# A change to a kernel

A Trainium2 kernel in Tile for eight cores. Each change is traced through the code before it is run; then its result is given, and at the end why.

## The kernel

This version passes the check below.

~~~python
import numpy as np
import ml_dtypes
import concourse.bass as bass
from concourse import mybir
F32 = mybir.dt.float32
BF16 = mybir.dt.bfloat16
F16 = mybir.dt.float16
ALU = mybir.AluOpType
ACTF = mybir.ActivationFunctionType
AX = mybir.AxisListType
HALF = 374
KT = 125
TT = 126
H = 8
D = 64
def input_shard_spec():
    return {}
def _consts():
    a = np.zeros((128, 256), np.float32)
    for col in range(256):
        j = col if col < 127 else col - 1
        if col == 127:
            a[127, col] = -1.0
            continue
        rights = 0
        while j > 0:
            parent = (j - 1) // 2
            right = j == 2 * parent + 2
            a[parent, col] = 1.0 if right else -1.0
            rights += int(right)
            j = parent
        a[127, col] = -float(rights)
    sel = np.zeros((128, 4, 8), np.float32)
    for two in range(2):
        for p in range(4):
            sel[64 * two:64 * two + 64, p, 2 * p + two] = 1.0
    return np.concatenate([np.eye(128, dtype=np.float32), a, sel.reshape(128, 32)], 1).astype(ml_dtypes.bfloat16)
def kernel(tc, ins, outs):
    nc = tc.nc
    V, S, G, T, SP = nc.vector, nc.scalar, nc.gpsimd, nc.tensor, nc.sync
    out = outs[0]
    const_d = nc.inline_tensor(_consts(), name="const_c")
    x = ins["x"][:, :, :].rearrange("b n c -> (b n) c")
    def two_blocks(name, width):
        ap = ins[name][:]
        return bass.AP(ap.tensor, ap.offset, [[width, 128], [127 * width, 2], [1, width]])
    def sv(v, lo, hi):
        return v.with_bounds(min_val=lo, max_val=hi)
    with (
        tc.sbuf_pool(name="w", bufs=1) as W,
        tc.sbuf_pool(name="work", bufs=2) as K,
        tc.psum_pool(name="small", bufs=2) as PS,
    ):
        big = tc.psum_pool(name="big", bufs=3)
        PB = big.__enter__()
        const = W.tile([128, 416], BF16, name="const")
        ident = const[:, 0:128]
        tree = const[:, 128:384]
        xq = W.tile([128, 2, 128], BF16, name="xq")
        xk = W.tile([128, 128], BF16, name="xk")
        xv = W.tile([128, 128], BF16, name="xv")
        xo = W.tile([128, 384], BF16, name="xo")
        kern = W.tile([128, 3, D], BF16, name="kern")
        wq = W.tile([65, 1536], BF16, name="wq")
        bn = W.tile([128, 4, D], BF16, name="bn")
        b0 = W.tile([128, D], BF16, name="b0")
        w0 = W.tile([128, 4, 2, D], BF16, name="w0")
        w1 = W.tile([128, 2, 65], BF16, name="w1")
        w2 = W.tile([128, 2, 4096], BF16, name="w2")
        b2 = W.tile([128, 2, D], BF16, name="b2")
        ET = mybir.EngineType
        eps = W.tile([128, 3], F32, name="eps")
        V.memset(eps[:, 0:1], 1e-3)
        V.memset(eps[:, 1:2], 1e-5)
        V.memset(eps[:, 2:3], float(np.log(4.0)))
        V.memset(xo[96:128, 128:384], 0.0)
        def offsets(pid):
            b, c7 = pid // 2, pid // 7
            q_off = sv(2 - b % 3, 0, 2)
            k_off = sv(2 - (pid * 2 + 1) % 3, 0, 2)
            v_off = sv(4 - (pid * 2 + 2) % 3 - c7 * 3, 0, 4)
            return q_off, k_off, v_off
        inv4 = W.tile([128, D], F32, name="inv4")
        with tc.manual_schedule(engines={ET.Activation}):
            S.dma_start(out=bn[:, 0, :], in_=ins["L0_tok_moving_var"][None, :].to_broadcast([128, D]))
            S.dma_start(out=const[:], in_=const_d[:, :])
            S.dma_start(out=kern[:], in_=ins["L0_tok_kernel"].rearrange("k c o -> c k o"))
            S.preload_act_table_set("natural_log_exp_and_others")
            offs_s = offsets(S.partition_id())
            S.activation(inv4[:], bn[:, 0, :], ACTF.Ln, bias=eps[:, 0:1])
            S.activation(inv4[:], inv4[:], ACTF.Exp, bias=eps[:, 2:3], scale=-0.5)
        with tc.manual_schedule(engines={ET.Pool}):
            for i, n in ((1, "L0_tok_bias"), (2, "L0_tok_moving_mean"), (3, "L0_tok_beta")):
                G.dma_start(out=bn[:, i, :], in_=ins[n][None, :].to_broadcast([128, D]))
            G.dma_start(out=wq[:64, :], in_=ins["L0_attn_Wqkv"][:, :])
            G.dma_start(out=wq[64:65, :], in_=ins["L0_attn_bqkv"][None, :])
            gpid = G.partition_id()
            d_off = sv((gpid % 2) * HALF + 2, 2, 376)
        offs_v = offsets(V.partition_id())
        with tc.manual_schedule(engines={ET.SP}):
            pid = SP.partition_id()
            b = pid // 2
            row_q = sv(b * 249 + (b // 3) * 3, 0, 750)
            row_k = sv((pid * HALF + 2992) // 3 + (pid // 4) * 2 + 2, 999, 1874)
            row_v = sv((pid * HALF + 5984) // 3 + ((pid + 6) // 8) * 2 + 4 - pid // 7, 1998, 2872)
            row_o = sv(pid * HALF + b * 2, 0, 2624)
            SP.dma_start(out=xq[:126, :, :], in_=x[bass.ds(row_q, 252), :].rearrange("(g p) c -> p g c", p=126))
            SP.dma_start(out=xk[:, :], in_=x[bass.ds(row_k, 128), :])
            SP.dma_start(out=xv[:, :], in_=x[bass.ds(row_v, 128), :])
            SP.dma_start(out=xo[0:125, :], in_=x[bass.ds(row_o, 375), :].rearrange("(p c) n -> p (c n)", c=3))
            SP.dma_start(out=xo[125:126, 0:128], in_=x[bass.ds(row_o + 375, 1), :])
            w0v = ins["L0_attn_W0"].rearrange("(d p two) o -> two d p o", p=4, two=2)
            for two in range(2):
                SP.dma_start(out=w0[64 * two:64 * two + 64, :, two, :], in_=w0v[two])
            SP.dma_start(out=b0[:], in_=ins["L0_attn_b0"][None, :].to_broadcast([128, D]))
            SP.dma_start(out=w1[:, :, 0:64], in_=two_blocks("L0_ffn_w1s", 64))
            SP.dma_start(out=w1[:, :, 64:65], in_=two_blocks("L0_ffn_b1s", 1))
            SP.dma_start(out=b2[:], in_=two_blocks("L0_ffn_b2s", 64))
            w2f = ins["L0_ffn_w2s"].rearrange("n d o -> n (d o)")
            for part in range(2):
                for blk in range(2):
                    SP.dma_start(out=w2[:, blk, 2048 * part:2048 * part + 2048], in_=w2f[127 * blk:127 * blk + 128, 2048 * part:2048 * part + 2048])
        shift = W.tile([128, D], F32, name="shift")
        ks = W.tile([128, 3, D], BF16, name="ks")
        ksi = W.tile([128, 3, D], F16, name="ksi")
        V.tensor_scalar(ks[:], kern[:], 0.0, 0.5, ALU.is_ge, ALU.subtract)
        V.tensor_tensor(ksi[:], ks[:], inv4[:, None, :].to_broadcast([128, 3, D]), ALU.mult)
        V.tensor_tensor(shift[:], bn[:, 1, :], bn[:, 2, :], ALU.subtract)
        V.tensor_tensor(shift[:], shift[:], inv4[:], ALU.mult)
        V.scalar_tensor_tensor(shift[:], shift[:], 0.25, bn[:, 3, :], ALU.mult, ALU.add)
        shift16 = W.tile([1, D], F16, name="shift16")
        V.tensor_copy(shift16[:], shift[0:1, :])
        lnT = W.tile([65, 4, 128], F16, name="lnT")
        ones = W.tile([1, 128], F16, name="ones")
        V.memset(ones[:], 1.0)
        V.memset(lnT[64:65, :, :], 1.0)
        ident16 = W.tile([128, 128], F16, name="ident16")
        V.tensor_copy(ident16[:], ident)
        wr = [W.tile([65, 512], BF16, name=f"wr{c}") for c in range(3)]
        for c in range(3):
            dst = wr[c][:].rearrange("j (h d) -> j d h", h=8)
            src = wq[:, c * 512:c * 512 + 512].rearrange("j (d h) -> j d h", h=8)
            if c == 2:
                G.tensor_copy(dst, src)
            else:
                S.copy(dst, src)
        xsA = W.tile([128, 512], BF16, name="xsA")
        V.memset(xsA[:, 252:256], 0.5)
        ln = [W.tile([128, D], F16, name=f"ln{i}") for i in range(4)]
        st = W.tile([128, 4, 6], F32, name="st")
        mv = W.tile([128, 4, 2], F32, name="mv")
        rs = W.tile([128, 4], F32, name="rs")
        nmr = W.tile([128, 4], F32, name="nmr")
        def tokens(srcs, col, groups, cvs, pool, tag):
            tp = pool.tile([128, 256], BF16, name="tp", tag=tag)
            at = 0
            for s in srcs:
                n = s.shape[0]
                T.transpose(tp[:, at:at + n], s, ident[:n, :n])
                at += n
            V.tensor_scalar(xsA[:, col:col + at], tp[:, 0:at], 0.0, 0.5, ALU.is_ge, ALU.subtract)
            for i, first in groups:
                for k in range(3):
                    T.matmul(cvs[:TT, i, :], lhsT=xsA[:, first + k:first + k + TT], rhs=ksi[:, k, :], start=k == 0, stop=False)
                T.matmul(cvs[:TT, i, :], lhsT=ones[:, :TT], rhs=shift16[:], start=False, stop=True)
        def normalize(lo, hi, cvs):
            for i in range(lo, hi):
                V.bn_stats(st[:TT, i, :], cvs[:TT, i, :])
            for i in range(lo, hi):
                V.bn_aggr(mv[:TT, i, :], st[:TT, i, :])
            S.activation(rs[:TT, lo:hi], mv[:TT, lo:hi, 1], ACTF.Ln, bias=eps[:TT, 1:2])
            S.activation(rs[:TT, lo:hi], rs[:TT, lo:hi], ACTF.Exp, scale=-0.5)
            V.scalar_tensor_tensor(nmr[:TT, lo:hi], mv[:TT, lo:hi, 0], -1.0, rs[:TT, lo:hi], ALU.mult, ALU.mult)
            for i in range(lo, hi):
                if i % 2 == 0:
                    V.tensor_scalar(ln[i][:TT, :], cvs[:TT, i, :], mv[:TT, i, 0:1], rs[:TT, i:i + 1], ALU.subtract, ALU.mult)
                else:
                    S.activation(ln[i][:TT, :], cvs[:TT, i, :], ACTF.Identity, bias=nmr[:TT, i:i + 1], scale=rs[:TT, i:i + 1])
            lp = PS.tile([64, 4, 128], F16, name="lp", tag="s")
            for i in range(lo, hi):
                T.transpose(lp[:, i, :TT], ln[i][:TT, :], ident16[:TT, :TT])
            V.tensor_copy(lnT[:64, lo:hi, :TT], lp[:, lo:hi, :TT])
        cv = PB.tile([128, 4, D], F32, name="cv", tag="b")
        tokens([xq[:126, 0, :], xq[:126, 1, :]], 0, ((0, 0), (1, 125)), cv, PS, "s")
        tokens([xk[:, :]], 256, ((2, 256),), cv, PS, "s")
        normalize(0, 3, cv)
        z2T = [W.tile([65, n, 128], F16, name=f"z2T{n}") for n in (2, 1)]
        for t in z2T:
            G.memset(t[:, :, :], 1.0)
        qT = W.tile([128, 4, 768], F16, name="qT")
        kT = W.tile([128, 4, 392], F16, name="kT")
        vT = W.tile([128, 4, 384], F16, name="vT")
        G.memset(qT[:, :, 744:768], 0.0)
        G.memset(vT[:, :, 372:384], 0.0)
        G.memset(kT[:, :, 376:392], 0.0)
        G.memset(w0[0:64, :, 1, :], 0.0)
        G.memset(w0[64:128, :, 0, :], 0.0)
        mhalf = W.tile([128, 1], F32, name="mhalf")
        G.memset(mhalf[:], -0.5)
        sel = W.tile([128, 4, 8], F16, name="sel")
        G.tensor_copy(sel[:], const[:, 384:416].rearrange("q (p h) -> q p h", p=4))
        shift_b0 = W.tile([128, D], F32, name="shift_b0")
        G.tensor_tensor(shift_b0[:], shift[:], b0[:], ALU.add)
        xsO = W.tile([128, 3, TT], BF16, name="xsO")
        def interleaved(t, p, off, n):
            return t[:, p, bass.ds(off, 3 * n)].rearrange("p (t c) -> p c t", c=3)
        def project(dst, c, p, rhs):
            T.matmul(dst, lhsT=wr[c][:, 128 * p:128 * p + 128], rhs=rhs, start=True, stop=True)
        def q_ab(p, qp):
            V.tensor_scalar(interleaved(qT, p, offs_v[0], 250)[:, 0:2, :], qp, 0.125, None, ALU.mult)
        def q_c(p, qp):
            S.mul(interleaved(qT, p, offs_s[0], 250)[:, 2, :], qp, 0.125)
        def q_all(p, qp):
            V.tensor_scalar(interleaved(qT, p, offs_v[0], 250), qp, 0.125, None, ALU.mult)
        def qk_proj(p):
            qa = PS.tile([128, 2, 250], F32, name="qa", tag="s")
            kp = PS.tile([128, 3, TT], F32, name="kp", tag="s")
            for c in range(2):
                project(qa[:, c, :], c, p, lnT[:, 0:2, :125])
            for c in range(3):
                project(kp[:, c, :], c, p, lnT[:, 2, :TT])
            yield
            q_ab(p, qa[:])
            S.copy(interleaved(kT, p, offs_s[1], TT), kp[:])
            qc = PS.tile([128, 250], F32, name="qc", tag="s")
            project(qc[:], 2, p, lnT[:, 0:2, :125])
            yield
            q_c(p, qc[:])
        def v_tokens():
            tp = PS.tile([128, 128], BF16, name="tpv", tag="s")
            T.transpose(tp[:], xv[:, :], ident)
            yield
            V.tensor_scalar(xsA[:, 384:512], tp[:], 0.0, 0.5, ALU.is_ge, ALU.subtract)
            cvv = PS.tile([128, D], F32, name="cvv", tag="s")
            for k in range(3):
                T.matmul(cvv[:TT, :], lhsT=xsA[:, 384 + k:384 + k + TT], rhs=ksi[:, k, :], start=k == 0, stop=False)
            T.matmul(cvv[:TT, :], lhsT=ones[:, :TT], rhs=shift16[:], start=False, stop=True)
            yield
            V.bn_stats(st[:TT, 3, :], cvv[:TT, :])
            yield
            V.bn_aggr(mv[:TT, 3, :], st[:TT, 3, :])
            S.activation(rs[:TT, 3:4], mv[:TT, 3, 1:2], ACTF.Ln, bias=eps[:TT, 1:2])
            S.activation(rs[:TT, 3:4], rs[:TT, 3:4], ACTF.Exp, scale=-0.5)
            yield
            V.tensor_scalar(ln[3][:TT, :], cvv[:TT, :], mv[:TT, 3, 0:1], rs[:TT, 3:4], ALU.subtract, ALU.mult)
            lpv = PS.tile([64, 128], F16, name="lpv", tag="s")
            T.transpose(lpv[:, :TT], ln[3][:TT, :], ident16[:TT, :TT])
            yield
            V.tensor_copy(lnT[:64, 3, :TT], lpv[:, :TT])
        def v_proj(p):
            vp = PS.tile([128, 3, TT], F32, name="vp", tag="s")
            for c in range(3):
                project(vp[:, c, :], c, p, lnT[:, 3, :TT])
            yield
            if p % 2 == 0:
                V.tensor_copy(interleaved(vT, p, offs_v[2], TT), vp[:])
            else:
                S.copy(interleaved(vT, p, offs_s[2], TT), vp[:])
        hb = W.tile([128, 3, D], F32, name="hb")
        def own_tokens():
            op = PS.tile([128, 3, 128], BF16, name="op", tag="s")
            for c in range(3):
                T.transpose(op[:, c, :TT], xo[:TT, 128 * c:128 * c + 128], ident[:TT, :TT])
            yield
            V.tensor_scalar(xsO[:], op[:, :, :TT], 0.0, 0.5, ALU.is_ge, ALU.subtract)
            oc = PS.tile([128, 3, D], F32, name="oc", tag="s")
            for c in range(3):
                for k in range(3):
                    m, cc = (c + k) // 3, (c + k) % 3
                    T.matmul(oc[:KT, c, :], lhsT=xsO[:, cc, m:m + KT], rhs=ks[:, k, :], start=k == 0, stop=k == 2)
            yield
            V.tensor_tensor(hb[:KT], oc[:KT], inv4[:KT, None, :].to_broadcast([KT, 3, D]), ALU.mult)
            G.tensor_tensor(hb[:KT], hb[:KT], shift_b0[:KT, None, :].to_broadcast([KT, 3, D]), ALU.add)
        w1T = W.tile([65, 2, 128], BF16, name="w1T")
        def tree_weights():
            wp = PS.tile([65, 2, 128], BF16, name="wp", tag="s")
            for blk in range(2):
                T.transpose(wp[:, blk, :], w1[:, blk, :], ident)
            yield
            S.copy(w1T[:], wp[:])
            G.memset(w1T[:64, 0, 127:128], 0.0)
            G.memset(w1T[64:65, 0, 127:128], 1.0)
        Gt = W.tile([128, 3, H, D], F16, name="Gt")
        nm = W.tile([128, 3, H], F32, name="nm")
        sm = W.tile([128, 3, H], F32, name="sm")
        dg = W.tile([128, 3, H], F32, name="dg")
        def g_tile(c):
            gp = PS.tile([128, 512], F32, name="gp", tag="s")
            for p in range(4):
                T.matmul(gp[:KT, 128 * p:128 * p + 128], lhsT=vT[:, p, 4 + c:4 + c + 373:3], rhs=w0[:, p, :, :].rearrange("q t o -> q (t o)"), start=True, stop=True)
            yield
            (S.copy if c == 1 else V.tensor_copy)(Gt[:KT, c].rearrange("p h o -> p (h o)"), gp[:KT, :])
        def diag_products(prods):
            for c in range(3):
                prods[c] = K.tile([128, 4, 128], F16, name="prod", bufs=3)
                qd = qT[:, :, bass.ds(d_off + c, 375)].rearrange("p h (t c) -> p h t c", c=3)[:, :, :, 0]
                G.tensor_tensor(prods[c][:, :, :KT], kT[:, :, 2 + c:2 + c + 373:3], qd, ALU.mult)
            yield
        def diag(prods):
            dq = PS.tile([128, 3, H], F32, name="dq", tag="s")
            for c in range(3):
                for p in range(4):
                    T.matmul(dq[:KT, c, :], lhsT=prods[c][:, p, :KT], rhs=sel[:, p, :], start=p == 0, stop=p == 3)
            yield
            V.tensor_copy(dg[:KT], dq[:KT])
        sps = {}
        def scores(u):
            c, h = divmod(u, H)
            p, p0 = h // 2, 64 * (h % 2)
            sp = sps[u] = PB.tile([128, 2, 512], F32, name="sp", tag="b")
            for s in range(2):
                T.matmul(sp[:, s, :374], lhsT=kT[p0:p0 + 64, p, 2 + c:2 + c + 382:3], rhs=qT[p0:p0 + 64, p, 2 + 374 * s:376 + 374 * s], start=True, stop=True)
        def softmax(u):
            c, h = divmod(u, H)
            sp = sps.pop(u)
            V.tensor_reduce(nm[:KT, c, h:h + 1], sp[:KT, :, :374], axis=AX.XY, op=ALU.max, negate=True)
            junk = K.tile([128, 2, 374], BF16, name="junk")
            S.activation(junk[:KT], sp[:KT, :, :374], ACTF.Exp, bias=nm[:KT, c, h:h + 1], accum_out=sm[:KT, c, h:h + 1])
        ew = W.tile([128, 3, H], F32, name="ew")
        rw = W.tile([128, 3, H], F32, name="rw")
        aw = W.tile([128, 3, H], F32, name="aw")
        gm = W.tile([128, 3, H, D], F16, name="gm")
        h2 = W.tile([128, 3, D], F32, name="h2")
        z2 = W.tile([128, 3, D], F16, name="z2")
        st2 = W.tile([128, 3, 6], F32, name="st2")
        mv2 = W.tile([128, 3, 2], F32, name="mv2")
        rs2 = W.tile([128, 3], F32, name="rs2")
        hps = {}
        def weigh_1(c, lo, hi):
            V.tensor_tensor(ew[:KT, c, lo:hi], dg[:KT, c, lo:hi], nm[:KT, c, lo:hi], ALU.add)
            V.reciprocal(rw[:KT, c, lo:hi], sm[:KT, c, lo:hi])
            S.activation(ew[:KT, c, lo:hi], ew[:KT, c, lo:hi], ACTF.Exp)
        def weigh_2(c, lo, hi, eng):
            V.tensor_tensor(aw[:KT, c, lo:hi], ew[:KT, c, lo:hi], rw[:KT, c, lo:hi], ALU.mult)
            eng.tensor_tensor(gm[:KT, c, lo:hi, :], Gt[:KT, c, lo:hi, :], aw[:KT, c, lo:hi, None].to_broadcast([KT, hi - lo, D]), ALU.mult)
        def mix(c, lo, hi):
            if lo == 0:
                hps[c] = PS.tile([128, D], F32, name="hp", tag="s")
            for h in range(lo, hi):
                T.matmul(hps[c][:], lhsT=ident16[:KT, :], rhs=gm[:KT, c, h, :], start=h == 0, stop=h == H - 1)
        def add_h(c):
            V.tensor_tensor(h2[:KT, c, :], hps.pop(c)[:KT, :], hb[:KT, c, :], ALU.add)
        def norm_stats(cs):
            for c in cs:
                V.bn_stats(st2[:KT, c, :], h2[:KT, c, :])
            for c in cs:
                V.bn_aggr(mv2[:KT, c, :], st2[:KT, c, :])
            lo, hi = cs[0], cs[-1] + 1
            G.tensor_scalar(rs2[:KT, lo:hi], mv2[:KT, lo:hi, 1], 1e-5, None, ALU.add)
            G.tensor_tensor(rs2[:KT, lo:hi], rs2[:KT, lo:hi], mhalf[:KT, 0:1].to_broadcast([KT, hi - lo]), ALU.pow)
        def norm_apply(cs):
            for c in cs:
                V.tensor_scalar(z2[:KT, c, :], h2[:KT, c, :], mv2[:KT, c, 0:1], rs2[:KT, c:c + 1], ALU.subtract, ALU.mult)
            zp = PS.tile([64, 2, 128], F16, name="zp", tag="s")
            for i, c in enumerate(cs):
                T.transpose(zp[:, i, :KT], z2[:KT, c, :], ident16[:KT, :KT])
            return zp
        class Paths:
            def __init__(self, n):
                self.n = n
                self.zT = z2T[0] if n == 2 else z2T[1]
                self.al = W.tile([128, 2, n, 128], F32, name=f"al{n}")
                self.g = W.tile([128, n, 128], BF16, name=f"g{n}")
                self.pw = W.tile([128, 2, n, 128], BF16, name=f"pw{n}")
            def copy(self, zp):
                V.tensor_copy(self.zT[:64, :, :KT], zp[:, 0:self.n, :KT])
            def logits(self):
                self.lg = PS.tile([128, 2, self.n, 128], F32, name="lg", tag="s")
                for blk in range(2):
                    T.matmul(self.lg[:, blk], lhsT=w1T[:, blk, :], rhs=self.zT[:], start=True, stop=True)
            def turns(self):
                V.tensor_scalar(self.g[:], self.lg[:, 0], 0.0, None, ALU.is_gt)
                S.activation(self.al[:], self.lg[:], ACTF.Abs)
            def tree(self):
                self.cp = PS.tile([128, 2, self.n, 128], F32, name="cp", tag="s")
                for blk in range(2):
                    T.matmul(self.cp[:, blk], lhsT=tree[:, 128 * blk:128 * blk + 128], rhs=self.g[:], start=True, stop=True)
            def gelu(self, i):
                S.activation(self.al[:, :, i], self.al[:, :, i], ACTF.Gelu)
            def weights(self, i):
                V.scalar_tensor_tensor(self.pw[:, :, i], self.cp[:, :, i], -0.5, self.al[:, :, i], ALU.is_ge, ALU.mult)
        pws, accs, wes, sums = {}, {}, {}, {}
        def leaf_weights(c, q):
            pw = pws[c]
            wes[c, q] = [PW.tile([128, 512], F32, name="we", tag="we") for _ in range(2)]
            for s in (1, 0):
                for blk in range(2):
                    T.matmul(wes[c, q][s][:], lhsT=pw[:, blk, :], rhs=w2[:, blk, 1024 * q + 512 * s:1024 * q + 512 * s + 512], start=blk == 0, stop=blk == 1)
        def leaf_scale(c, q):
            we = wes.pop((c, q))
            zzs = []
            for s in (1, 0):
                zz = K.tile([128, 8, D], BF16, name=f"zz{s}", bufs=4)
                src = we[s][:KT, :].rearrange("p (d o) -> p d o", d=8)
                d0 = 16 * q + 8 * s
                xb = z2[:KT, c, d0:d0 + 8, None].to_broadcast([KT, 8, D])
                if s == 1:
                    ev = K.tile([128, 8, D], BF16, name="ev", bufs=3)
                    S.copy(ev[:KT], src)
                    G.tensor_tensor(zz[:KT], ev[:KT], xb, ALU.mult)
                else:
                    V.tensor_tensor(zz[:KT], src, xb, ALU.mult)
                zzs.insert(0, zz)
            sums[c, q] = zzs
        def leaf_add(c, q):
            if (c, q) == (2, 3):
                sums[c, q] = [sums.pop((c, 2))] + sums[c, q]
                return
            a, b_ = sums[c, q]
            V.tensor_tensor(a[:KT], a[:KT], b_[:KT], ALU.add)
            sums[c, q] = a
            if q % 2 == 1:
                prev = sums.pop((c, q - 1))
                V.tensor_tensor(a[:KT], a[:KT], prev[:KT], ALU.add)
                sums[c, q] = [a]
        def leaf_sum(c, q):
            if q % 2 == 0:
                return
            if q == 1:
                accs[c] = PS.tile([128, D], F32, name="acc", tag="s")
                for blk in range(2):
                    T.matmul(accs[c][:], lhsT=pws[c][:, blk, :], rhs=b2[:, blk, :], start=blk == 0, stop=False)
            parts = sums.pop((c, q))
            for i, zz in enumerate(parts):
                for dd in range(8):
                    T.matmul(accs[c][:], lhsT=ident[:KT, :], rhs=zz[:KT, dd, :], start=False, stop=q == 3 and i == len(parts) - 1 and dd == 7)
        grp = [list(range(8))]
        mine = [W.tile([128, n, D], BF16, name=f"mine{n}") for n in (2, 1)]
        every = [W.tile([128, 8, n, D], BF16, name=f"every{n}") for n in (2, 1)]
        for t in mine:
            G.memset(t[96:128, :, :], 0.0)
        oap = out[:, :, :]
        def send(i, first, rows):
            n = 2 - i
            with tc.collective(replica_groups=grp, shared_outs=[every[i][:]], sems=1) as cc:
                (recv,) = cc.sems
                cc.remote_dma_broadcast_einops(every[i][:].rearrange("p r c o -> p r (c o)"), mine[i][:].rearrange("p c o -> p (c o)"), remote_sem=recv, repeat="R p f -> S p R f")
                cc.wait_inc(recv, 16, acquire=[every[i][:]])
            SP.dma_start(out=bass.AP(oap.tensor, oap.offset + first * D, [[3 * D, rows], [HALF * D, 8], [1, n * D]]), in_=every[i][:rows].rearrange("p r c o -> p r (c o)"))
        prods = {}
        fibers = {4: [v_tokens(), diag_products(prods)], 10: [diag(prods)], 2: [qk_proj(3)], 16: [own_tokens()]}
        for p in range(4):
            fibers.setdefault(9 + p, []).append(v_proj(p))
        for c in range(3):
            fibers.setdefault(13 + c, []).append(g_tile(c))
        fibers.setdefault(6, []).append(tree_weights())
        pa, pb = Paths(2), Paths(1)
        def late():
            weigh_1(slice(0, 2), 0, 8)
            yield
            weigh_2(0, 0, 8, G)
            yield
            weigh_2(1, 0, 8, G)
            mix(0, 0, 8)
            yield
            add_h(0)
            mix(1, 0, 8)
            yield
            add_h(1)
            norm_stats([0, 1])
            yield
            yield
            zp = norm_apply([0, 1])
            yield
            pa.copy(zp)
            pa.logits()
            weigh_1(2, 0, 6)
        with tc.manual_schedule(engines={ET.PE, ET.Activation, ET.DVE}):
            qps = [PB.tile([128, 4, 256], F32, name="qp", tag="b") for _ in range(2)]
            kps = [PS.tile([128, 3, TT], F32, name="kp", tag="s") for _ in range(2)]
            def first(p):
                for c in range(3):
                    project(qps[p][:, c, 0:250], c, p, lnT[:, 0:2, :125])
                yield
                for c in range(3):
                    project(kps[p][:, c, :], c, p, lnT[:, 2, :TT])
                yield
            f0, f1 = first(0), first(1)
            next(f0)
            next(f0)
            q_all(0, qps[0][:, 0:3, 0:250])
            S.copy(interleaved(kT, 0, offs_s[1], TT), kps[0][:])
            next(f1)
            scores(0)
            next(f1)
            scores(1)
            q_all(1, qps[1][:, 0:3, 0:250])
            S.copy(interleaved(kT, 1, offs_s[1], TT), kps[1][:])
            live = [qk_proj(2)]
            next(live[0])
            fibers[16].append(late())
            for u in range(24):
                softmax(u)
                live += fibers.get(u, [])
                live = [f for f in live if next(f, 0) is None]
                if u + 2 < 24:
                    scores(u + 2)
            assert not live, live
        big.__exit__(None, None, None)
        with tc.psum_pool(name="leaf", bufs=6) as PW, tc.manual_schedule(engines={ET.PE, ET.Activation, ET.DVE}):
            warm = PW.tile([128, 512], F32, name="warm", tag="we")
            for n in range(8):
                T.matmul(warm[:], lhsT=ident, rhs=w2[:, 0, 512 * n:512 * n + 512], start=True, stop=True)
            pa.turns()
            weigh_1(2, 6, 8)
            weigh_2(2, 0, 6, G)
            pa.tree()
            mix(2, 0, 6)
            weigh_2(2, 6, 8, V)
            mix(2, 6, 8)
            pa.gelu(0)
            pa.gelu(1)
            add_h(2)
            norm_stats([2])
            pa.weights(0)
            pa.weights(1)
            pws[0], pws[1], pws[2] = pa.pw[:, :, 0], pa.pw[:, :, 1], pb.pw[:, :, 0]
            units = [(c, q) for c in range(3) for q in range(4)]
            leaf_weights(*units[0])
            zp = norm_apply([2])
            for u in units[1:3]:
                leaf_weights(*u)
            for n, u in enumerate(units):
                leaf_scale(*u)
                if n == 0:
                    pb.copy(zp)
                    pb.logits()
                if n == 1:
                    pb.turns()
                    pb.tree()
                if n == 2:
                    pb.gelu(0)
                    pb.weights(0)
                if n + 3 < len(units):
                    leaf_weights(*units[n + 3])
                if n > 0:
                    leaf_add(*units[n - 1])
                    leaf_sum(*units[n - 1])
                    c, q = units[n - 1]
                    if q == 3:
                        V.tensor_tensor(mine[0][:KT, c, :], accs[c][:KT, :], h2[:KT, c, :], ALU.add)
                if n == 8:
                    send(0, 0, 125)
            leaf_add(2, 3)
            leaf_sum(2, 3)
            V.tensor_tensor(mine[1][:KT, 0, :], accs[2][:KT, :], h2[:KT, 2, :], ALU.add)
        send(1, 2, 124)
~~~

## The check

Each version is built for the chip and then run in the instruction-level simulator with its race detector on. The run must end, and the outputs must be finite and agree with the reference within bounds. A version can fail by a data race, a semaphore race, a deadlock, NaN or inf, wrong values, a read of memory that it has not written, or a refusal by the build. The simulator fills memory that was never written with NaN and refuses most reads of bytes that still belong to an earlier tile. Tile gives a tile its slot at its first write; tiles of one tag take their slots in the order in which the code first writes them, while other ready work may be reordered; a deadlock over slots is found when the kernel is built. The race detector takes semaphore waits and drains, with what follows from them, as order. Queue order serves between TensorE's matmuls and transposes, except in the row-tile case below; on another engine it does not order a compute instruction's write after an earlier compute instruction's read, whatever the distance. It also counts as data races, when nothing orders them, two engines on one PSUM bank and 32-partition quadrant, reads included; two matmuls from different row tiles of one tiling mode into one bank and quadrant; and two Pool instructions in which different Q7 cores both read or both write the same 16 partitions, the cores being counted from each operand's start partition. A wait on an engine's compute instruction covers its earlier compute instructions. Most reads of SBUF or PSUM bytes last written under another tensor's name are refused, padding included.

## Change 1, to the kernel above

~~~diff
--- before.py
+++ after.py
@@ -76,26 +76,24 @@
         V.memset(xo[96:128, 128:384], 0.0)
         def offsets(pid):
             b, c7 = pid // 2, pid // 7
-            q_off = sv(2 - b % 3, 0, 2)
+            q_off = (sv(4 - b % 3, 2, 4), sv(2 - b % 3, 0, 2))
             k_off = sv(2 - (pid * 2 + 1) % 3, 0, 2)
             v_off = sv(4 - (pid * 2 + 2) % 3 - c7 * 3, 0, 4)
             return q_off, k_off, v_off
         inv4 = W.tile([128, D], F32, name="inv4")
         with tc.manual_schedule(engines={ET.Activation}):
+            S.preload_act_table_set("natural_log_exp_and_others")
             S.dma_start(out=bn[:, 0, :], in_=ins["L0_tok_moving_var"][None, :].to_broadcast([128, D]))
             S.dma_start(out=const[:], in_=const_d[:, :])
             S.dma_start(out=kern[:], in_=ins["L0_tok_kernel"].rearrange("k c o -> c k o"))
-            S.preload_act_table_set("natural_log_exp_and_others")
             offs_s = offsets(S.partition_id())
-            S.activation(inv4[:], bn[:, 0, :], ACTF.Ln, bias=eps[:, 0:1])
-            S.activation(inv4[:], inv4[:], ACTF.Exp, bias=eps[:, 2:3], scale=-0.5)
+            S.dma_start(out=wq[:64, :], in_=ins["L0_attn_Wqkv"][:, :])
         with tc.manual_schedule(engines={ET.Pool}):
             for i, n in ((1, "L0_tok_bias"), (2, "L0_tok_moving_mean"), (3, "L0_tok_beta")):
                 G.dma_start(out=bn[:, i, :], in_=ins[n][None, :].to_broadcast([128, D]))
-            G.dma_start(out=wq[:64, :], in_=ins["L0_attn_Wqkv"][:, :])
             G.dma_start(out=wq[64:65, :], in_=ins["L0_attn_bqkv"][None, :])
             gpid = G.partition_id()
-            d_off = sv((gpid % 2) * HALF + 2, 2, 376)
+            half = sv(gpid % 2, 0, 1)
         offs_v = offsets(V.partition_id())
         with tc.manual_schedule(engines={ET.SP}):
             pid = SP.partition_id()
@@ -121,78 +119,79 @@
                 for blk in range(2):
                     SP.dma_start(out=w2[:, blk, 2048 * part:2048 * part + 2048], in_=w2f[127 * blk:127 * blk + 128, 2048 * part:2048 * part + 2048])
         shift = W.tile([128, D], F32, name="shift")
+        shift16 = W.tile([1, D], F16, name="shift16")
         ks = W.tile([128, 3, D], BF16, name="ks")
         ksi = W.tile([128, 3, D], F16, name="ksi")
-        V.tensor_scalar(ks[:], kern[:], 0.0, 0.5, ALU.is_ge, ALU.subtract)
-        V.tensor_tensor(ksi[:], ks[:], inv4[:, None, :].to_broadcast([128, 3, D]), ALU.mult)
-        V.tensor_tensor(shift[:], bn[:, 1, :], bn[:, 2, :], ALU.subtract)
-        V.tensor_tensor(shift[:], shift[:], inv4[:], ALU.mult)
-        V.scalar_tensor_tensor(shift[:], shift[:], 0.25, bn[:, 3, :], ALU.mult, ALU.add)
-        shift16 = W.tile([1, D], F16, name="shift16")
-        V.tensor_copy(shift16[:], shift[0:1, :])
         lnT = W.tile([65, 4, 128], F16, name="lnT")
         ones = W.tile([1, 128], F16, name="ones")
-        V.memset(ones[:], 1.0)
-        V.memset(lnT[64:65, :, :], 1.0)
         ident16 = W.tile([128, 128], F16, name="ident16")
-        V.tensor_copy(ident16[:], ident)
         wr = [W.tile([65, 512], BF16, name=f"wr{c}") for c in range(3)]
-        for c in range(3):
-            dst = wr[c][:].rearrange("j (h d) -> j d h", h=8)
-            src = wq[:, c * 512:c * 512 + 512].rearrange("j (d h) -> j d h", h=8)
-            if c == 2:
-                G.tensor_copy(dst, src)
-            else:
-                S.copy(dst, src)
         xsA = W.tile([128, 512], BF16, name="xsA")
-        V.memset(xsA[:, 252:256], 0.5)
         ln = [W.tile([128, D], F16, name=f"ln{i}") for i in range(4)]
         st = W.tile([128, 4, 6], F32, name="st")
         mv = W.tile([128, 4, 2], F32, name="mv")
         rs = W.tile([128, 4], F32, name="rs")
         nmr = W.tile([128, 4], F32, name="nmr")
-        def tokens(srcs, col, groups, cvs, pool, tag):
-            tp = pool.tile([128, 256], BF16, name="tp", tag=tag)
-            at = 0
-            for s in srcs:
-                n = s.shape[0]
-                T.transpose(tp[:, at:at + n], s, ident[:n, :n])
-                at += n
-            V.tensor_scalar(xsA[:, col:col + at], tp[:, 0:at], 0.0, 0.5, ALU.is_ge, ALU.subtract)
-            for i, first in groups:
+        def reorder(eng_copy, c):
+            eng_copy(wr[c][:].rearrange("j (h d) -> j d h", h=8), wq[:, c * 512:c * 512 + 512].rearrange("j (d h) -> j d h", h=8))
+        def conv(cv, first, k):
+            T.matmul(cv[:TT, 0:D], lhsT=xsA[:, first + k:first + k + TT], rhs=ksi[:, k, :], start=k == 0, stop=False)
+        def conv_shift(cv):
+            T.matmul(cv[:TT, 0:D], lhsT=ones[:, :TT], rhs=shift16[:], start=False, stop=True)
+        with tc.manual_schedule(engines={ET.DVE, ET.Activation, ET.PE}):
+            V.memset(lnT[64:65, :, :], 1.0)
+            V.memset(ones[:], 1.0)
+            V.tensor_copy(ident16[:], ident)
+            V.tensor_scalar(ks[:], kern[:], 0.0, 0.5, ALU.is_ge, ALU.subtract)
+            S.activation(inv4[:], bn[:, 0, :], ACTF.Ln, bias=eps[:, 0:1])
+            S.activation(inv4[:], inv4[:], ACTF.Exp, bias=eps[:, 2:3], scale=-0.5)
+            V.tensor_tensor(ksi[:], ks[:], inv4[:, None, :].to_broadcast([128, 3, D]), ALU.mult)
+            tp = PS.tile([128, 256], BF16, name="tp", tag="s")
+            T.transpose(tp[:, 0:126], xq[:126, 0, :], ident[:126, :126])
+            T.transpose(tp[:, 126:252], xq[:126, 1, :], ident[:126, :126])
+            V.tensor_scalar(xsA[:, 0:252], tp[:, 0:252], 0.0, 0.5, ALU.is_ge, ALU.subtract)
+            tpk = PS.tile([128, 128], BF16, name="tpk", tag="s")
+            T.transpose(tpk[:], xk[:, :], ident)
+            V.tensor_scalar(xsA[:, 256:384], tpk[:], 0.0, 0.5, ALU.is_ge, ALU.subtract)
+            V.tensor_tensor(shift[:], bn[:, 1, :], bn[:, 2, :], ALU.subtract)
+            V.tensor_tensor(shift[:], shift[:], inv4[:], ALU.mult)
+            V.scalar_tensor_tensor(shift16[:], shift[0:1, :], 0.25, bn[0:1, 3, :], ALU.mult, ALU.add)
+            cvs = [PB.tile([128, 512], F32, name="cv", tag="b") for _ in range(3)]
+            for i, start in enumerate((0, 124, 256)):
                 for k in range(3):
-                    T.matmul(cvs[:TT, i, :], lhsT=xsA[:, first + k:first + k + TT], rhs=ksi[:, k, :], start=k == 0, stop=False)
-                T.matmul(cvs[:TT, i, :], lhsT=ones[:, :TT], rhs=shift16[:], start=False, stop=True)
-        def normalize(lo, hi, cvs):
-            for i in range(lo, hi):
-                V.bn_stats(st[:TT, i, :], cvs[:TT, i, :])
-            for i in range(lo, hi):
+                    conv(cvs[i], start, k)
+            for i in range(3):
+                conv_shift(cvs[i])
+            reorder(S.copy, 0)
+            for i in range(3):
+                V.bn_stats(st[:TT, i, :], cvs[i][:TT, 0:D])
+            for i in range(3):
                 V.bn_aggr(mv[:TT, i, :], st[:TT, i, :])
-            S.activation(rs[:TT, lo:hi], mv[:TT, lo:hi, 1], ACTF.Ln, bias=eps[:TT, 1:2])
-            S.activation(rs[:TT, lo:hi], rs[:TT, lo:hi], ACTF.Exp, scale=-0.5)
-            V.scalar_tensor_tensor(nmr[:TT, lo:hi], mv[:TT, lo:hi, 0], -1.0, rs[:TT, lo:hi], ALU.mult, ALU.mult)
-            for i in range(lo, hi):
-                if i % 2 == 0:
-                    V.tensor_scalar(ln[i][:TT, :], cvs[:TT, i, :], mv[:TT, i, 0:1], rs[:TT, i:i + 1], ALU.subtract, ALU.mult)
-                else:
-                    S.activation(ln[i][:TT, :], cvs[:TT, i, :], ACTF.Identity, bias=nmr[:TT, i:i + 1], scale=rs[:TT, i:i + 1])
+            S.activation(rs[:TT, 0:3], mv[:TT, 0:3, 1], ACTF.Ln, bias=eps[:TT, 1:2])
+            S.activation(rs[:TT, 0:3], rs[:TT, 0:3], ACTF.Exp, scale=-0.5)
+            reorder(V.tensor_copy, 1)
+            V.scalar_tensor_tensor(nmr[:TT, 1:2], mv[:TT, 1:2, 0], -1.0, rs[:TT, 1:2], ALU.mult, ALU.mult)
+            V.tensor_scalar(ln[2][:TT, :], cvs[2][:TT, 0:D], mv[:TT, 2, 0:1], rs[:TT, 2:3], ALU.subtract, ALU.mult)
+            S.activation(ln[1][:TT, :], cvs[1][:TT, 0:D], ACTF.Identity, bias=nmr[:TT, 1:2], scale=rs[:TT, 1:2])
+            V.tensor_scalar(ln[0][:TT, :], cvs[0][:TT, 0:D], mv[:TT, 0, 0:1], rs[:TT, 0:1], ALU.subtract, ALU.mult)
+            reorder(S.copy, 2)
             lp = PS.tile([64, 4, 128], F16, name="lp", tag="s")
-            for i in range(lo, hi):
+            for i in (2, 1, 0):
                 T.transpose(lp[:, i, :TT], ln[i][:TT, :], ident16[:TT, :TT])
-            V.tensor_copy(lnT[:64, lo:hi, :TT], lp[:, lo:hi, :TT])
-        cv = PB.tile([128, 4, D], F32, name="cv", tag="b")
-        tokens([xq[:126, 0, :], xq[:126, 1, :]], 0, ((0, 0), (1, 125)), cv, PS, "s")
-        tokens([xk[:, :]], 256, ((2, 256),), cv, PS, "s")
-        normalize(0, 3, cv)
+            V.tensor_copy(lnT[:64, 0:3, :TT], lp[:, 0:3, :TT])
         z2T = [W.tile([65, n, 128], F16, name=f"z2T{n}") for n in (2, 1)]
         for t in z2T:
             G.memset(t[:, :, :], 1.0)
-        qT = W.tile([128, 4, 768], F16, name="qT")
+        qT = W.tile([128, 2, 4, 392], F16, name="qT")
         kT = W.tile([128, 4, 392], F16, name="kT")
+        kz = W.tile([128, 2, 4, 392], F16, name="kz")
         vT = W.tile([128, 4, 384], F16, name="vT")
-        G.memset(qT[:, :, 744:768], 0.0)
+        G.memset(qT[:, :, :, 376:392], 0.0)
         G.memset(vT[:, :, 372:384], 0.0)
         G.memset(kT[:, :, 376:392], 0.0)
+        G.memset(kz[:, :, :, 376:392], 0.0)
+        G.memset(kz[64:128, 0, :, 0:376], 0.0)
+        G.memset(kz[0:64, 1, :, 0:376], 0.0)
         G.memset(w0[0:64, :, 1, :], 0.0)
         G.memset(w0[64:128, :, 0, :], 0.0)
         mhalf = W.tile([128, 1], F32, name="mhalf")
@@ -200,32 +199,43 @@
         sel = W.tile([128, 4, 8], F16, name="sel")
         G.tensor_copy(sel[:], const[:, 384:416].rearrange("q (p h) -> q p h", p=4))
         shift_b0 = W.tile([128, D], F32, name="shift_b0")
-        G.tensor_tensor(shift_b0[:], shift[:], b0[:], ALU.add)
+        G.tensor_scalar(shift_b0[:], shift[:], 0.25, None, ALU.mult)
+        G.tensor_tensor(shift_b0[:], shift_b0[:], bn[:, 3, :], ALU.add)
+        G.tensor_tensor(shift_b0[:], shift_b0[:], b0[:], ALU.add)
         xsO = W.tile([128, 3, TT], BF16, name="xsO")
         def interleaved(t, p, off, n):
             return t[:, p, bass.ds(off, 3 * n)].rearrange("p (t c) -> p c t", c=3)
         def project(dst, c, p, rhs):
             T.matmul(dst, lhsT=wr[c][:, 128 * p:128 * p + 128], rhs=rhs, start=True, stop=True)
-        def q_ab(p, qp):
-            V.tensor_scalar(interleaved(qT, p, offs_v[0], 250)[:, 0:2, :], qp, 0.125, None, ALU.mult)
-        def q_c(p, qp):
-            S.mul(interleaved(qT, p, offs_s[0], 250)[:, 2, :], qp, 0.125)
-        def q_all(p, qp):
-            V.tensor_scalar(interleaved(qT, p, offs_v[0], 250), qp, 0.125, None, ALU.mult)
+        def q_proj(p, i, pool, tag):
+            qp = pool.tile([128, 3, TT], F32, name="qp", tag=tag)
+            for c in range(3):
+                project(qp[:, c, :], c, p, lnT[:, i, :TT])
+            return qp
+        def k_proj(p, pool, tag):
+            kp = pool.tile([128, 3, TT], F32, name="kp", tag=tag)
+            for c in range(3):
+                project(kp[:, c, :], c, p, lnT[:, 2, :TT])
+            return kp
+        def q_store(p, i, qp):
+            if i == 0:
+                V.tensor_scalar(interleaved(qT[:, 0], p, offs_v[0][0], TT), qp[:], 0.125, None, ALU.mult)
+            else:
+                S.mul(interleaved(qT[:, 1], p, offs_s[0][1], TT), qp[:], 0.125)
+        def k_store(p, kp):
+            S.copy(interleaved(kT, p, offs_s[1], TT), kp[:])
+            for two in range(2):
+                p0 = 64 * two
+                G.tensor_copy(kz[p0:p0 + 64, two, p, 2:378], kT[p0:p0 + 64, p, 2:378])
         def qk_proj(p):
-            qa = PS.tile([128, 2, 250], F32, name="qa", tag="s")
-            kp = PS.tile([128, 3, TT], F32, name="kp", tag="s")
-            for c in range(2):
-                project(qa[:, c, :], c, p, lnT[:, 0:2, :125])
-            for c in range(3):
-                project(kp[:, c, :], c, p, lnT[:, 2, :TT])
-            yield
-            q_ab(p, qa[:])
-            S.copy(interleaved(kT, p, offs_s[1], TT), kp[:])
-            qc = PS.tile([128, 250], F32, name="qc", tag="s")
-            project(qc[:], 2, p, lnT[:, 0:2, :125])
-            yield
-            q_c(p, qc[:])
+            kp = k_proj(p, PS, "s")
+            qa = q_proj(p, 0, PS, "s")
+            yield
+            k_store(p, kp)
+            q_store(p, 0, qa)
+            qb = q_proj(p, 1, PS, "s")
+            yield
+            q_store(p, 1, qb)
         def v_tokens():
             tp = PS.tile([128, 128], BF16, name="tpv", tag="s")
             T.transpose(tp[:], xv[:, :], ident)
@@ -233,8 +243,8 @@
             V.tensor_scalar(xsA[:, 384:512], tp[:], 0.0, 0.5, ALU.is_ge, ALU.subtract)
             cvv = PS.tile([128, D], F32, name="cvv", tag="s")
             for k in range(3):
-                T.matmul(cvv[:TT, :], lhsT=xsA[:, 384 + k:384 + k + TT], rhs=ksi[:, k, :], start=k == 0, stop=False)
-            T.matmul(cvv[:TT, :], lhsT=ones[:, :TT], rhs=shift16[:], start=False, stop=True)
+                conv(cvv, 384, k)
+            conv_shift(cvv)
             yield
             V.bn_stats(st[:TT, 3, :], cvv[:TT, :])
             yield
@@ -293,7 +303,7 @@
         def diag_products(prods):
             for c in range(3):
                 prods[c] = K.tile([128, 4, 128], F16, name="prod", bufs=3)
-                qd = qT[:, :, bass.ds(d_off + c, 375)].rearrange("p h (t c) -> p h t c", c=3)[:, :, :, 0]
+                qd = qT[:, bass.ds(half, 1), :, 4 + c:4 + c + 373:3][:, 0]
                 G.tensor_tensor(prods[c][:, :, :KT], kT[:, :, 2 + c:2 + c + 373:3], qd, ALU.mult)
             yield
         def diag(prods):
@@ -306,10 +316,10 @@
         sps = {}
         def scores(u):
             c, h = divmod(u, H)
-            p, p0 = h // 2, 64 * (h % 2)
+            p = h // 2
             sp = sps[u] = PB.tile([128, 2, 512], F32, name="sp", tag="b")
             for s in range(2):
-                T.matmul(sp[:, s, :374], lhsT=kT[p0:p0 + 64, p, 2 + c:2 + c + 382:3], rhs=qT[p0:p0 + 64, p, 2 + 374 * s:376 + 374 * s], start=True, stop=True)
+                T.matmul(sp[:, s, :374], lhsT=kz[:, h % 2, p, 2 + c:2 + c + 382:3], rhs=qT[:, s, p, 4:378], start=True, stop=True)
         def softmax(u):
             c, h = divmod(u, H)
             sp = sps.pop(u)
@@ -466,26 +476,24 @@
             pa.logits()
             weigh_1(2, 0, 6)
         with tc.manual_schedule(engines={ET.PE, ET.Activation, ET.DVE}):
-            qps = [PB.tile([128, 4, 256], F32, name="qp", tag="b") for _ in range(2)]
-            kps = [PS.tile([128, 3, TT], F32, name="kp", tag="s") for _ in range(2)]
-            def first(p):
-                for c in range(3):
-                    project(qps[p][:, c, 0:250], c, p, lnT[:, 0:2, :125])
-                yield
-                for c in range(3):
-                    project(kps[p][:, c, :], c, p, lnT[:, 2, :TT])
-                yield
-            f0, f1 = first(0), first(1)
-            next(f0)
-            next(f0)
-            q_all(0, qps[0][:, 0:3, 0:250])
-            S.copy(interleaved(kT, 0, offs_s[1], TT), kps[0][:])
-            next(f1)
+            kp0 = k_proj(0, PS, "s")
+            qp0 = [q_proj(0, i, PB, "b") for i in range(2)]
+            kp1 = k_proj(1, PS, "s")
+            for two, copy, offs in ((0, V.tensor_copy, offs_v), (1, S.copy, offs_s)):
+                p0 = 64 * two
+                copy(interleaved(kz[p0:p0 + 64, two], 0, offs[1], TT), kp0[p0:p0 + 64])
+            for i in range(2):
+                q_store(0, i, qp0[i])
+            qp1 = q_proj(1, 0, PS, "s")
             scores(0)
-            next(f1)
+            k_store(1, kp1)
+            q_store(1, 0, qp1)
+            qp1 = q_proj(1, 1, PS, "s")
             scores(1)
-            q_all(1, qps[1][:, 0:3, 0:250])
-            S.copy(interleaved(kT, 1, offs_s[1], TT), kps[1][:])
+            q_store(1, 1, qp1)
+            for two in range(2):
+                p0 = 64 * two
+                G.tensor_copy(kT[p0:p0 + 64, 0, 2:378], kz[p0:p0 + 64, two, 0, 2:378])
             live = [qk_proj(2)]
             next(live[0])
             fibers[16].append(late())
~~~

### Trace

**Step 1. Hunks in order.**
- `q_off` becomes a pair (2..4 and 0..2). The `wq[:64]` load moves from Pool to Activation, the table preload moves up, and `d_off` becomes `half`.
- The front end is rewritten as one manual block. It has three `cv` tiles of tag "b" (2 KiB each), `tpk` apart from `tp`, q group 1 starting at 124, and no memset of `xsA[:, 252:256]`. `shift` loses its scale and beta.
- `qT` becomes [128,2,4,392], `kz` is new, and there are new Pool memsets.
- `shift_b0` takes three Pool operations. The q and k projection helpers change, and Pool copies run between `kT` and `kz`.
- `v_tokens` uses `conv`, `diag_products` indexes `qT` by `half`, and `scores` uses K=128.
- The start of the attention block is reordered.

**Step 2. Does the conv window leave written columns?** `conv` reads `xsA[:, first + k:first + k + TT]`. Start 0 gives 0..127. Start 124 with k=2 gives 126..251. Start 256 with k=2 gives 258..383. Writers are `xsA[:, 0:252]`, `xsA[:, 256:384]` and, later, 384:512. Columns 252..255 are no longer read, so the lost memset has no reader.

**Step 3. Are the q positions right?** Formerly the column was 2−b%3+3·tok+c, and half s was read from 2+374s.
- Half 0 now writes at 4−b%3 and reads `4:378`, a uniform shift of 2.
- Half 1 holds tokens 124+t, whose old column was 372+(2−b%3)+3t+c. The new column is 2−b%3+3t+c, a shift of 372, and old 376 lands at 4.
- Coverage for half 0: offset 2 writes 2..379 and offset 4 writes 4..381. For half 1: offset 0 writes 0..377 and offset 2 writes 2..379. All of 4..377 is covered, and 381 is below 392.

The indices agree.

**Step 4. The diagonal.** `4 + c:4 + c + 373:3` has 125 elements. At c=2 the last is 378, which is either projected or zero from `qT[:, :, :, 376:392]`. The `kT` side ends at 376. Row 124 of c=2 is not stored to `out` (`send(1, 2, 124)`). `half` is a Pool register used by a Pool instruction. Shapes are [128,4,125] on both sides.

**Step 5. Is `kz` wholly written where `scores` reads?** The stationary slice is `2 + c:2 + c + 382:3`, 128 columns, at most 4+381=385.
- Columns 376..391 are zeroed for all partitions. The inactive half is zeroed in 0:376.
- The active half comes from the copy 2:378, or for p=0 from k_off (0..2) over 378 columns. Column 2 is reached by every offset, and column 375 is below 0+378.
- With zeros in the other head's rows, the K=128 sum equals the K=64 sum, provided `qT` is finite on all 128 partitions. `project` writes all 128.
- Rows ≥125 of `sp` are never read (`[:KT]`).

There is no NaN source.

**Step 6. `kT` for p=0.** It is written from `kz` columns 2:378, and `diag_products` starts at 2+c. This holds, since 376 ≤ 377.

**Step 7. Slots of tag "b" (three, 4 KiB each).** The order is cv0, cv1, cv2, qp0a, qp0b, qp1a, sp0, qp1b, sp1, sp2.
- sp0 needs qp0a freed by DVE `q_store(0, 0)`. qp1b needs qp0b freed by ACT `q_store(0, 1)`. sp1 needs qp1a freed by `q_store(1, 0)`. sp2 needs qp1b freed by ACT.
- Each freeing instruction depends only on earlier work. The ACT order is kz half, q(0,1), k(1), q(1,1), and none of these waits on a later matmul.
- Banks: 3×2+2×1=8.

There is no cycle.

**Step 8. Slots of tag "s" (two).** The order is tp, tpk, lp, kp0, kp1, kp2, qa2, qb2. kp2 needs kp0's readers (DVE and ACT). qa2 needs `k_store(1)`'s ACT copy, issued after kp1. qb2 needs a slot whose reader, `k_store(2)`, is issued before it.
- Loop: u=0 stores k2 and q2a, u=1 stores q2b, and scores(4) comes at u=2.
- `qk_proj(3)` starts at u=2 and ends at u=4, before scores(6) and before `diag_products`, which comes later in `live`.
- At u=23 no new scores are issued.

The order serves.

**Step 9. Front block queues.** On DVE, `ksi` waits for ACT's `inv4`, which needs only `eps` and `bn`. PE's convs wait for `xsA` and `ksi`, and `conv_shift` waits for `shift16`. ACT's `reorder(S.copy, 0)` waits for the two `wq` loads only. Each wait points backwards. The three accumulation groups lie in different slots, so no group's `first_mm` clears another's bits; the Trainium skill's PSUM page confines the clear to one 2 KiB bank.

**Step 10. Values of `shift`.** `shift16` = 0.25·shift+beta, and Pool computes 0.25·shift, then +beta, then +b0. `nmr` is made only for column 1, its sole reader. Unchanged arithmetic.

**Step 11. Can the `wq` load be refused on ACT?** The Trainium skill's DMA page allows casts only from Pool. The base loads `moving_var`, `kernel` and `W0` into BF16 from ACT and SP, so those inputs are BF16. The dtype of `Wqkv` is not printed. A small risk stays open.

**Step 12. PSUM sharing.** `copy(..., kp0[p0:p0 + 64])` has DVE on partitions 0..63 and ACT on 64..127. These are quadrants 0,1 against 2,3. The PSUM page says different quadrants of one bank do not collide.

**Step 13. Pool cores.** `kz[64:128, ...]` operations are served by cores 0..3, and full-height ones by 4..7 there.
- Writes: the full memset 376:392 overlaps copy columns 376,377. For p=0 DVE and ACT write those bytes after waiting for Pool's memset. Pool's copy for p≥1 waits for a later ACT copy, so the memset is finished.
- The zero memsets stop at 376, disjoint from the full one in bytes, which does not by itself clear different cores writing the same 16 partitions. The `kT` p=0 copy waits for the DVE and ACT `kz` writes, hence behind the memsets.
- Its result is read by `diag_products` across cores, a true dependency that Tile must give a wait.

**Step 14. Pool reads.** `k_store(3)` reads `kT[64:128, 3]` with cores 0..3 at u=3. `diag_products` reads the same bytes with cores 4..7 at u=4. The p=0 dependency covers only earlier copies, and q(3,1) on ACT follows a PE projection issued before scores(6). So no printed data dependency orders this pair; whether Tile adds a wait is not shown. The base's `G.memset(w0[64:128, :, 0, :])` beside the full-height `mhalf` memset is the write form of such a pair by partition, also with no data dependency, in a version that passes. That suggests, without proving, that it is ordered.

**Step 15. Weighing.** Indices, slots, banks and values agree. The open points are the Pool pairs of steps 13 and 14 and the unseen dtype of step 11. The riskiest new access is the K=128 read of `kz`, closed by `G.memset(kz[64:128, 0, :, 0:376], 0.0)` with its companions. A pass is forecast, with a data race as the main alternative.

Verdict before the run: it passes the check (chance of passing: 70 in 100).

### Result

The version passed the check.

## Why change 1 passed

A near version read memory that it had not written, or went out of bounds:

~~~text
concourse.bass_interp.WorkerFailure: Worker process crashed during simulation: 1 (exit code 1), 2 (exit code 1), 4 (exit code 1), 5 (exit code 1), 7 (exit code 1), 8 (exit code 1)
Worker 1 raised RuntimeError: Attempt to read data for sbuf tensor kT_245 (id: 43) accessed memory that's partially uninitialized
(The other workers' errors are in this exception's `raised`, and on stderr.)
~~~

From that version to this one:

~~~diff
--- before.py
+++ after.py
@@ -227,5 +227,5 @@
             for two in range(2):
                 p0 = 64 * two
-                G.tensor_copy(kz[p0:p0 + 64, two, p, 0:384], kT[p0:p0 + 64, p, 0:384])
+                G.tensor_copy(kz[p0:p0 + 64, two, p, 2:378], kT[p0:p0 + 64, p, 2:378])
         def qk_proj(p):
             kp = k_proj(p, PS, "s")
@@ -494,5 +494,5 @@
             for two in range(2):
                 p0 = 64 * two
-                G.tensor_copy(kT[p0:p0 + 64, 0, 0:384], kz[p0:p0 + 64, two, 0, 0:384])
+                G.tensor_copy(kT[p0:p0 + 64, 0, 2:378], kz[p0:p0 + 64, two, 0, 2:378])
             live = [qk_proj(2)]
             next(live[0])
~~~

The easiest place to break is a block copy of `kT` whose live columns start at a core-dependent offset. `k_off = sv(2 - (pid * 2 + 1) % 3, 0, 2)` is 1, 2, 0, 1, 2, 0, 1, 2 for cores 0 to 7. `S.copy(interleaved(kT, p, offs_s[1], TT), kp[:])` writes 378 columns from there; the only other early writer is `G.memset(kT[:, :, 376:392], 0.0)`. Offset 1 leaves column 0 unwritten; offset 2 leaves columns 0 and 1.

The near version copied `0:384` and was refused for `kT` being "partially uninitialized". The message lists workers 1, 2, 4, 5, 7, 8. Counted from one, the missing 3 and 6 are cores 2 and 5, exactly those with offset 0. The failing read is the `k_store` copy: `diag_products`, the only other reader of `kT`, starts at column 2.

`kz[p0:p0 + 64, two, p, 2:378], kT[p0:p0 + 64, p, 2:378]` closes it: every offset has reached column 2, and offset 0 writes through 377. The return copy for pair 0 reads `kz` at `2:378` for the same reason, since its active half also starts at the offset. Nothing needed is lost: keys are read from `2 + c` onward, and columns 378 to 391 of `kz` are written by `G.memset(kz[:, :, :, 376:392], 0.0)`; for pair 0 the projection overwrites 378, and at offset 2 also 379, where its offset is above 0, but those columns feed only rows of `sp` from 125 on, which are not read. The rule, that unwritten bytes may as a rule not be read, comes from the check and the message.

On a chip. No chip run of this version is shown, and a pass in the simulator leaves that open.

The trace in hindsight. Step 5 decided it with "column 2 is reached by every offset", but it tested the start for pair 0's direct writes and never for the `kT` source of the later copies.

Step 7 is false in its order: `qp1 = q_proj(1, 0, PS, "s")` and `qp1 = q_proj(1, 1, PS, "s")` put both q tiles of pair 1 under tag "s". Tag "b" goes cv0, cv1, cv2, qp0a, qp0b, sp0, sp1, sp2, so none of its tiles waits for qp1a or qp1b.

Step 8 is false for the same reason: its order leaves those two tiles out between kp1 and kp2. With two slots, qp1a comes after kp0 and kp1, and kp2 and qa2 come after qp1a and qp1b, not after kp0 and kp1. No cycle follows: the reads by `q_store(1, 0, qp1)` and `q_store(1, 1, qp1)` are issued before kp2 and qa2 and wait for no later matmul.

Step 13's "hence behind the memsets" is too wide: the DVE and ACT writes overlap only `G.memset(kz[:, :, :, 376:392], 0.0)`, not the two later zero memsets.

Step 11 rested on an unprinted dtype; the build accepted the load. Step 14 rested on a guess from `w0` and `mhalf`; the detector reported nothing, though what orders that Pool read pair is not shown.

To carry over. When a whole-block copy is added on a buffer written at a core-dependent offset, take the columns written under every offset value and check that the copy's first and last column lie inside all of them, memsets included.
